# A change to a kernel

A Trainium2 kernel in raw Bass. Each change is traced through the code before it is run; then its result is given, and at the end why.

## The inputs

From the reference program:

~~~python
kernel_name = 'mk_sandwich_d1_jaxref_r4_fd27de'
_drawn_inputs = setup_inputs
def setup_inputs(seed: int=0):
    np.random.seed(seed)
    _w = jnp.asarray
    def _L0_attn_setup():
        import jax, jax.numpy as jnp
        import numpy as np
        key = jax.random.key(seed)
        k1, k2, k3 = jax.random.split(key, 3)
        B, L, D = (8, 1024, 256)
        s = 1.0 / np.sqrt(D)
        return {'x': jax.random.normal(k1, (B, L, D), dtype=jnp.float32), 'Wg': jax.random.normal(k2, (D, D), dtype=jnp.float32) * s, 'bg': jnp.zeros((D,), dtype=jnp.float32), 'Wo': jax.random.normal(k3, (D, D), dtype=jnp.float32) * s, 'bo': jnp.zeros((D,), dtype=jnp.float32)}
    _L0_attn_in = _L0_attn_setup()
    def _L0_ffn_setup():
        import jax, jax.numpy as jnp
        import numpy as np
        E = 8
        C = 320
        D = 256
        H = 1024
        B, S = (4, 512)
        key = jax.random.key(seed)
        ks = jax.random.split(key, 12)
        sc = 0.02
        return {'input': jax.random.normal(ks[0], (B, S, D), jnp.float32), 'router_w': jax.random.normal(ks[1], (D, E), jnp.float32) * sc, 'router_b': jnp.zeros((E,), jnp.float32), 'w1': jax.random.normal(ks[2], (E, D, H), jnp.float32) * sc, 'b1': jnp.zeros((E, H), jnp.float32), 'w2': jax.random.normal(ks[3], (E, H, D), jnp.float32) * sc, 'b2': jnp.zeros((E, D), jnp.float32), 'ow1': jax.random.normal(ks[4], (D, H), jnp.float32) * sc, 'ob1': jnp.zeros((H,), jnp.float32), 'ow2': jax.random.normal(ks[5], (H, D), jnp.float32) * sc, 'ob2': jnp.zeros((D,), jnp.float32)}
    _L0_ffn_in = _L0_ffn_setup()
    _d = {'L0_attn_x': _L0_attn_in['x'], 'L0_attn_Wg': _L0_attn_in['Wg'], 'L0_attn_bg': _L0_attn_in['bg'], 'L0_attn_Wo': _L0_attn_in['Wo'], 'L0_attn_bo': _L0_attn_in['bo'], 'L0_ffn_router_w': _L0_ffn_in['router_w'], 'L0_ffn_router_b': _L0_ffn_in['router_b'], 'L0_ffn_w1': _L0_ffn_in['w1'], 'L0_ffn_b1': _L0_ffn_in['b1'], 'L0_ffn_w2': _L0_ffn_in['w2'], 'L0_ffn_b2': _L0_ffn_in['b2'], 'L0_ffn_ow1': _L0_ffn_in['ow1'], 'L0_ffn_ob1': _L0_ffn_in['ob1'], 'L0_ffn_ow2': _L0_ffn_in['ow2'], 'L0_ffn_ob2': _L0_ffn_in['ob2']}
    _x0 = _d['L0_attn_x']
    _d['L0_attn_x'] = jax.random.normal(jax.random.fold_in(jax.random.key(seed), 1), (16, 1024, 256), dtype=_x0.dtype)
    del _x0
    return _d
def setup_inputs(seed=0):
    import zlib
    import numpy as np
    out = dict(_drawn_inputs(seed))
    spreads = {'L0_attn_bg': (0.0, 0.1),
     'L0_attn_bo': (0.0, 0.1),
     'L0_ffn_router_b': (0.0, 0.1),
     'L0_ffn_b1': (0.0, 0.1),
     'L0_ffn_b2': (0.0, 0.1),
     'L0_ffn_ob1': (0.0, 0.1),
     'L0_ffn_ob2': (0.0, 0.1)}
    factors = {}
    for name, (base, spread) in spreads.items():
        noise = np.random.default_rng([zlib.crc32(name.encode()), seed]).standard_normal(out[name].shape)
        drawn = base * np.exp(spread * noise) if base else spread * noise
        out[name] = jnp.asarray(drawn.astype(out[name].dtype))
    for name, factor in factors.items():
        out[name] = (out[name] * factor).astype(out[name].dtype)
    return out
~~~

## The kernel

This version passes the check below. Parts that the changes do not touch are left out, as marked.

~~~python
from contextlib import ExitStack
import concourse.bass as bass
from concourse import mybir
ALU = mybir.AluOpType
ACT = mybir.ActivationFunctionType
F32 = mybir.dt.float32
F32R = mybir.dt.float32r
BF16 = mybir.dt.bfloat16
I32 = mybir.dt.int32
AX_X = mybir.AxisListType.X
P = 128
D = 256
DC = D // P
H = 1024
HC = H // P
E = 8
C = 320
TG = 4
GT = TG * P
ROW = D + 3
PITCH = 260
ET = -(-C // P)
EPS = 1e-5
NOWHERE = 1.0e6
TIE = 2.0 ** -25
def grp(i, u, k):
    return i + (u + k) // 2, (u + k) % 2
def cnt(g, n, k):
    return g[0] * (2 * n) + (g[1] * n + k)
def landed(g, n=1):
    return g[0] * (16 * n) + 16 * n
def live(g, n):
    return not isinstance(g[0], int) or 0 <= 2 * g[0] + g[1] < n
def sure(g):
    return C // P if isinstance(g[0], int) and 2 * g[0] + g[1] == 0 else 0
def sandwich_kernel(nc, x, Wg, bg, Wo, bo, router_w, router_b, w1, b1, w2, b2, ow1, ob1, ow2, ob2, out):
    B, L, _ = x.shape
    N = B * L
    NG = N // GT
    assert L == 2 * GT and Wg.shape == (D, D) and w1.shape == (E, D, H)
    out_rows = out.rearrange("b l d -> (b l) d")
    with ExitStack() as ctx:
# ... lines 43 to 48 left out
        xbuf = nc.dram_tensor("xbuf", [E * C, ROW], F32).ap()
        stage = sb("stage", [P, 2, 2048])
        WgT = [sb(f"WgT_{p}", [P, DC, D], F32R) for p in ("hi", "lo")]
        WoT = [sb(f"WoT_{p}", [P, DC, D], F32R) for p in ("hi", "lo")]
        rw = sb("rw", [P, DC, 2 * E], F32R)
        rw_raw = sb("rw_raw", [P, DC, E])
        W1 = [[sb(f"W1_{p}{v}", [P, DC, H], F32R) for p in ("hi", "lo")] for v in range(2)]
        W2 = [[sb(f"W2_{p}{v}", [P, HC, D], F32R) for p in ("hi", "lo")] for v in range(2)]
        bias_rows = sb("bias_rows", [P, P])
        biasT = sb("biasT", [P, P])
        neg_bg = sb("neg_bg", [P, DC])
        bo_b = sb("bo_b", [P, D])
        ob2_b = sb("ob2_b", [P, D])
        b2_b = sb("b2_b", [P, E, D])
        rb_b = sb("rb_b", [P, E])
        OB1 = E * HC
        BG = OB1 + HC
# ... lines 66 to 70 left out
        mhalf = sb("mhalf", [P, TG])
# ... lines 72 to 74 left out
        xin = [sb(f"xin{v}", [P, TG, D]) for v in range(2)]
        xe = [xin[v][:].rearrange("p t d -> p (t d)")[:, 0:ET * PITCH].rearrange("p (t d) -> p t d", d=PITCH)
              for v in range(2)]
        tok = sb("tok", [P, TG, D])
        ngx = sb("ngx", [P, DC, GT])
        xnT_hi = sb("xnT_hi", [P, DC, GT], F32R)
        xnT_lo = sb("xnT_lo", [P, DC, GT], F32R)
        keep = sb("keep", [P, DC, GT])
        hst = [sb(f"hst{v}", [P, DC, GT]) for v in range(2)]
        hst_hi = sb("hst_hi", [P, DC, GT], F32R)
        hst_lo = sb("hst_lo", [P, DC, GT], F32R)
        att = sb("att", [P, TG, D])
        x1 = [sb(f"x1_{v}", [P, TG, PITCH]) for v in range(2)]
        tok2 = sb("tok2", [P, TG, D])
        xfT_hi = sb("xfT_hi", [P, DC, GT], F32R)
        xfT_lo = sb("xfT_lo", [P, DC, GT], F32R)
# ... lines 91 to 96 stand in the diff
        mv = [sb(f"mv{k}", [P, TG, 2]) for k in range(4)]
        veps = [sb(f"veps{k}", [P, TG]) for k in range(4)]
        nmean = [sb(f"nmean{k}", [P, TG]) for k in range(4)]
        rstd = {k: sb(f"rstd{k}", [P, TG]) for k in (0, 1, 3)}
        nmr = {k: sb(f"nmr{k}", [P, TG]) for k in (0, 1, 3)}
        lgT = sb("lgT", [2 * E, GT])
        lg = [sb(f"lg{k}", [P, TG, E]) for k in range(3)]
# ... lines 104 to 109 left out
        rk = [sb(f"rk{k}", [P, TG, E]) for k in range(4)]
        slot = sb("slot", [P, TG])
        idx = [sb(f"idx{v}", [P, TG], I32) for v in range(2)]
        oidx = [sb(f"oidx{v}", [P, ET], I32) for v in range(2)]
        psT = ctx.enter_context(nc.psum_tensor("psT", [P, DC, GT], F32))
        psA = ctx.enter_context(nc.psum_tensor("psA", [P, 2, GT], F32))
        psH = ctx.enter_context(nc.psum_tensor("psH", [P, 2, GT], F32))
# ... lines 117 to 122 stand in the diff
        s_x_in = sems("s_x_in")
        s_xbuf0 = sem("s_xbuf0")
        s_w = {n: sem(f"s_w_{n}") for n in ("wg", "wo", "rw", "ow", "bias", "bcast", "b2")}
        s_const = sem("s_const")
        s_held = sem("s_held")
        s_held_pe = sem("s_held_pe")
        s_held_v = sem("s_held_v")
# ... lines 130 to 141 left out
        s_st = [sem(f"s_st{k}") for k in range(4)]
        s_ag = [sem(f"s_ag{k}") for k in range(4)]
        s_ve = [sem(f"s_ve{k}") for k in range(4)]
        s_rs = [sem(f"s_rs{k}") for k in range(4)]
        s_nm = [sem(f"s_nm{k}") for k in range(4)]
# ... lines 147 to 176 left out
        s_hid_hi = sem("s_hid_hi")
        s_hid_lo = sem("s_hid_lo")
        s_l2 = sem("s_l2")
        s_y = sem("s_y")
        s_z = sem("s_z")
        s_out = sem("s_out")
# ... lines 183 to 185 left out
        s_we_lo = sem("s_we_lo")
        s_xe = sems("s_xe")
        s_oidx = sem("s_oidx")
        s_pre = sem("s_pre")
        s_fin = sems("s_fin")
        s_tail_z = sem("s_tail_z")
        s_tail_out = sem("s_tail_out")
        EL1 = cnt((NG // 2, 0), HC, 0)
# ... lines 194 to 199 left out
        def _(sp):
# ... lines 201 to 210 left out
            sp.dma_start(bias_rows[0:OB1, :], b1.rearrange("e (j p) -> (e j) p", p=P)).then_inc(s_w["bias"], 16)
            sp.dma_start(bias_rows[OB1:BG, :], ob1.rearrange("(j p) -> j p", p=P)).then_inc(s_w["bias"], 16)
            sp.dma_start(bias_rows[BG:BG + DC, :], bg.rearrange("(j p) -> j p", p=P)).then_inc(s_w["bias"], 16)
            load((0, 1))
            for dst, src in ((bo_b[:], bo), (ob2_b[:], ob2), (rb_b[:], router_b)):
                sp.dma_start(dst, src.partition_broadcast(P)).then_inc(s_w["bcast"], 16)
# ... lines 217 to 219 left out
            sp.dma_start(b2_b[:], b2.partition_broadcast(P)).then_inc(s_w["b2"], 16)
            sp.wait_ge(s_const, 1)
            sp.dma_start(xbuf.rearrange("(n p) c -> p n c", p=P),
                         zrow[:].unsqueeze(1).to_broadcast([P, E * C // P, ROW])).then_inc(s_xbuf0, 16)
# ... lines 224 to 229 left out
            def store(g):
                i, v = g
                t0 = sure(g)
                sp.wait_ge(s_out, cnt(g, 1, 1))
# ... lines 234 to 256 left out
            def load_rows(e):
                i, v = e
                ei = i * 2 + v
# ... lines 260 to 263 left out
                sp.dma_start(xe[v][0:C - full, C // P, 0:ROW], rows[full:C]).then_inc(s_xe[v], 16)
            sp.wait_ge(s_we_hi, 4)
            sp.wait_ge(s_we_lo, 4)
# ... lines 267 to 272 left out
            sp.wait_ge(s_we_lo, 8)
            load_w2((0, 1))
            def estep(i, u):
# ... lines 276 to 279 left out
                sp.wait_ge(s_we_lo, cnt(nxt, 8, 4))
# ... lines 281 to 284 left out
                sp.wait_ge(s_we_lo, cnt(nxt, 8, 8))
# ... lines 286 to 292 left out
        def _(pool):
# ... lines 294 to 306 left out
            pool.iota(id_int[:], pattern=[[GT, 2], [P, TG]], base=0, channel_multiplier=1).then_inc(s_const, 1)
            pool.wait_ge(s_const, 1)
            for v in range(2):
                pool.tensor_copy(x1[v][:, :, D:D + 1], id_int[:, v, :].unsqueeze(2)).then_inc(s_id, 1)
            def deviation(k, g, n, extra=0, t0=0):
                pool.wait_ge(s_ve[k], cnt(g, 1, 1) + extra)
                pool.tensor_tensor(rstd[k][:, t0:n], veps[k][:, t0:n], mhalf[:, t0:n], ALU.pow).then_inc(s_rs[k], 1)
                pool.wait_ge(s_rs[k], cnt(g, 1, 1) + extra)
                pool.tensor_tensor(nmr[k][:, t0:n], nmean[k][:, t0:n], rstd[k][:, t0:n], ALU.mult).then_inc(s_nm[k], 1)
            def norm0(g):
                i, v = g
                deviation(0, g, TG)
                pool.wait_ge(s_nm[0], cnt(g, 1, 1))
                pool.wait_ge(s_T0, cnt(g, 2, 0))
                pool.sem_inc(s_held, 1)
                for t in range(TG):
                    last = pool.tensor_scalar(tok[:, t, :], xin[v][:, t, :], rstd[0][:, t:t + 1], nmr[0][:, t:t + 1],
                                              ALU.mult, ALU.add)
                last.then_inc(s_tok, 1)
            def dispatch(g, tiles):
                i, v = g
                pool.wait_ge(s_nm[2], cnt(g, 1, 1))
                pool.wait_ge(s_idx, cnt(g, 1, 1))
                pool.sem_inc(s_held, 1)
                for t in tiles:
                    pool.indirect_dma_start(out=xbuf, out_offset=bass.IndirectOffsetOnAxis(idx[v][:, t:t + 1], 0),
                                            in_=x1[v][:, t, 0:ROW], in_offset=None, bounds_check=E * C - 1,
                                            oob_is_err=False).then_inc(s_scat[v], 16)
            def renumber(g):
                i, v = g
                if live(grp(i, v, -2), NG):
                    pool.wait_ge(s_scat[v], landed(grp(i, v, -2), TG))
                    pool.sem_inc(s_held, 1)
                    pool.tensor_scalar(x1[v][:, :, D:D + 1], x1[v][:, :, D:D + 1], float(2 * GT), None, ALU.add)\
                        .then_inc(s_id, 1)
            def deviation2(g):
                i, v = g
                pool.wait_ge(s_ve[2], cnt(g, 1, 1))
                pool.tensor_tensor(x1[v][:, :, D + 1:D + 2], veps[2][:].unsqueeze(2), mhalf[:].unsqueeze(2), ALU.pow)\
                    .then_inc(s_rs[2], 1)
                pool.wait_ge(s_rs[2], cnt(g, 1, 1))
                pool.tensor_tensor(x1[v][:, :, D + 2:D + 3], nmean[2][:].unsqueeze(2), x1[v][:, :, D + 1:D + 2], ALU.mult)\
                    .then_inc(s_nm[2], 1)
            def norm2(g):
# ... lines 351 to 354 left out
                pool.wait_ge(s_nm[2], cnt(g, 1, 1))
                pool.wait_ge(s_T1, cnt(g, 2, 0))
                pool.sem_inc(s_held, 1)
                for t in range(TG):
                    last = pool.tensor_scalar(tok2[:, t, :], x1[v][:, t, 0:D], x1[v][:, t, D + 1:D + 2],
                                              x1[v][:, t, D + 2:D + 3], ALU.mult, ALU.add)
                last.then_inc(s_tok2, 1)
            def state_lo(g):
                i, v = g
                pool.wait_ge(s_wo, cnt(g, 2, 0))
                for c in range(DC):
                    pool.wait_ge(s_h_hi, cnt(g, 2, c + 1))
                    pool.tensor_tensor(hst_lo[:, c, :], hst[v][:, c, :], hst_hi[:, c, :].bitcast(F32), ALU.subtract)\
                        .then_inc(s_h_lo, 1)
            def step(i, u):
                prev, now, nxt, far = grp(i, u, -1), grp(i, u, 0), grp(i, u, 1), grp(i, u, 2)
                if live(prev, NG):
                    deviation(3, prev, TG, t0=sure(prev))
                if live(far, NG):
                    norm0(far)
                if live(nxt, NG):
                    deviation(1, nxt, TG)
# ... lines 377 to 386 left out
            deviation(1, (0, 0), TG)
# ... lines 388 to 397 left out
            def keep_rows(e):
                i, v = e
                if live(grp(i, v, -2), E):
                    pool.wait_ge(s_out, cnt(grp(i, v, -2), 1, 1) + NG)
                    pool.wait_ge(s_oidx, cnt(grp(i, v, -2), 1, 1))
                else:
                    pool.wait_ge(s_scat[v], landed((NG // 2 - 1, v), TG))
                    pool.wait_ge(s_out, cnt((NG // 2 - 1, v), 1, 1))
                pool.wait_ge(s_tok2, cnt(e, 1, 1) + NG)
                pool.sem_inc(s_held, 1)
                pool.tensor_copy(x1[v][:, 0:ET, 0:D + 1], xe[v][:, 0:ET, 0:D + 1]).then_inc(s_pre, 1)
            def rows_of(e):
                i, v = e
                pool.wait_ge(s_pre, cnt(e, 1, 1))
                if live(grp(i, v, -2), E):
# ... lines 413 to 432 stand in the diff
                    deviation(3, prev, ET, NG)
                if live(prev, E):
                    rows_of(prev)
                if live(nxt, E):
                    keep_rows(nxt)
                if live(prev, E):
                    store_rows(prev)
            last_group, last_expert = (NG // 2 - 1, 1), (E // 2 - 1, 1)
            keep_rows((0, 0))
            deviation(3, last_group, TG)
            keep_rows((0, 1))
            for v in range(2):
                pool.wait_ge(s_st_out[v], landed((NG // 2 - 1, 0)))
            estep(0, 1)
            with pool.Fori(1, E // 2 - 1) as i:
                for u in range(2):
                    estep(i, u)
# ... lines 450 to 457 stand in the diff
        def _(act):
            act.wait_ge(s_warm, 1)
            act.activation(warm[:], warm[:], ACT.Sigmoid)
            for n, W in enumerate((WgT, WoT)):
                act.wait_ge(s_wT, n + 1)
# ... lines 463 to 475 stand in the diff
                for t in range(TG):
                    last = act.activation(att[:, t, :], att[:, t, :], ACT.Identity, bias=nmr[1][:, t:t + 1],
                                          scale=rstd[1][:, t:t + 1])
                last.then_inc(s_u, 1)
            def norm3(g, n, base=0, t0=0):
                act.wait_ge(s_nm[3], cnt(g, 1, 1) + base)
                act.wait_ge(s_y, cnt(g, 2, 2) + 2 * base)
                for t in range(t0, n):
                    last = act.activation(ysb[:, t, :], ysb[:, t, :], ACT.Identity, bias=nmr[3][:, t:t + 1],
                                          scale=rstd[3][:, t:t + 1])
                last.then_inc(s_z, 1)
            def xn_hi(g):
                act.wait_ge(s_gate, cnt(g, 2, 0))
                for c in range(DC):
                    act.wait_ge(s_T0, cnt(g, 2, c + 1))
                    act.activation(xnT_hi[:, c, :], psT[:, c, :], ACT.Copy).then_inc(s_xn_hi, 1)
            def sigmoid(g):
                act.wait_ge(s_scan, cnt(g, 2, 0))
                for c in range(DC):
                    act.wait_ge(s_gate, cnt(g, 2, c + 1))
                    act.activation(keep[:, c, :], psA[:, c, :], ACT.Sigmoid, bias=neg_bg[:, c:c + 1], scale=-1.0)\
                        .then_inc(s_keep, 1)
            def state_hi(g):
                i, v = g
                act.wait_ge(s_wo, cnt(g, 2, 0))
                for c in range(DC):
                    act.wait_ge(s_scan, cnt(g, 2, c + 1))
                    act.activation(hst_hi[:, c, :], hst[v][:, c, :], ACT.Copy).then_inc(s_h_hi, 1)
            def xf_hi(g, n, base=0):
                act.wait_ge(s_l1, cnt(g, HC, 0) + HC * base)
                act.wait_ge(s_lgT, cnt(g, 1, 0) if not base else NG)
                for c in range(DC):
                    act.wait_ge(s_T1, cnt(g, 2, c + 1) + 2 * base)
                    act.activation(xfT_hi[:, c, 0:n], psT[:, c, 0:n], ACT.Copy).then_inc(s_xf_hi, 1)
            def logits_out(g):
                act.wait_ge(s_lgT, cnt(g, 1, 1))
                act.wait_ge(s_lg, cnt(g, 1, 0))
                act.activation(lgT[:], logitsT, ACT.Copy).then_inc(s_lgT_sb, 1)
            def weights_hi(e, j):
# ... lines 515 to 518 left out
                dst = (W1, W2)[m][v][0][:].rearrange("p a b -> p (a b)")
                act.activation(dst[:, q * 512:(q + 1) * 512], stage[:, m, q * 512:(q + 1) * 512], ACT.Copy)\
                    .then_inc(s_we_hi, 1)
            def step(i, u):
                now, nxt, far = grp(i, u, 0), grp(i, u, 1), grp(i, u, 2)
                run, up, ahead = live(now, NG), live(nxt, NG), live(far, NG)
                def hidden(js):
                    if run:
                        for j in js:
                            relu(now, j, GT, biasT[:, OB1 + j:OB1 + j + 1], at=sure(now) * P)
# ... lines 529 to 534 left out
                if live(grp(i, u, -1), NG):
                    norm3(grp(i, u, -1), TG, t0=sure(grp(i, u, -1)))
# ... lines 537 to 549 left out
                if up:
                    xf_hi(nxt, GT)
# ... lines 552 to 558 left out
            act.activation(rw[:, :, 0:E], rw_raw[:], ACT.Copy).then_inc(s_rw_hi, 1)
            xn_hi((0, 1))
            act.wait_ge(s_w["ow"], 32)
            for m, W in enumerate((W1, W2)):
                for q in range(2):
                    dst = W[1][0][:].rearrange("p a b -> p (a b)")
                    act.activation(dst[:, q * 1024:(q + 1) * 1024], stage[:, m, q * 1024:(q + 1) * 1024], ACT.Copy)\
# ... lines 566 to 568 left out
            xf_hi((0, 0), GT)
# ... lines 570 to 572 left out
            with act.Fori(1, NG // 2 - 1) as i:
                for u in range(2):
                    step(i, u)
            for u in range(2):
                step(NG // 2 - 1, u)
            def estep(i, u):
                prev, now, nxt = grp(i, u, -1), grp(i, u, 0), grp(i, u, 1)
# ... lines 580 to 586 stand in the diff
                        else:
                            norm3((NG // 2 - 1, 1), TG)
                    if more:
                        if j == 0:
                            act.wait_ge(s_l2, cnt(now, HC, 0) + EL1)
                        if j == HC - 1:
                            xf_hi(nxt, C, NG)
                        weights_hi(nxt, j)
            xf_hi((0, 0), C, NG)
# ... lines 596 to 603 left out
        def _(dve):
# ... lines 605 to 607 left out
            def read_rows(k, src, n, t0=0):
                for t in range(t0, n):
                    last = dve.bn_stats(st[k][:, t, :], src(t))
                last.then_inc(s_st[k], 1)
            def moments(k, g, n, base=0, t0=0):
                dve.wait_ge(s_st[k], cnt(g, 1, 1) + base)
                dve.sem_inc(s_held_v, 1)
                for t in range(t0, n):
                    last = dve.bn_aggr(mv[k][:, t, :], st[k][:, t, :])
                last.then_inc(s_ag[k], 1)
                dve.wait_ge(s_nm[k], cnt(g, 1, 0) + base)
                dve.wait_ge(s_ag[k], cnt(g, 1, 1) + base)
                dve.tensor_scalar(veps[k][:, t0:n].unsqueeze(2), mv[k][:, t0:n, 1:2], EPS, None, ALU.add)
                dve.tensor_scalar(nmean[k][:, t0:n].unsqueeze(2), mv[k][:, t0:n, 0:1], -1.0, None, ALU.mult)\
                    .then_inc(s_ve[k], 1)
# ... lines 623 to 632 left out
            def xn_lo(g):
                dve.wait_ge(s_gate, cnt(g, 2, 0))
                for c in range(DC):
                    dve.wait_ge(s_xn_hi, cnt(g, 2, c + 1))
                    dve.tensor_tensor(xnT_lo[:, c, :], psT[:, c, :], xnT_hi[:, c, :].bitcast(F32), ALU.subtract)\
                        .then_inc(s_xn_lo, 1)
            def recurrence(g):
# ... lines 640 to 642 left out
                for c in range(DC):
                    dve.wait_ge(s_keep, cnt(g, 2, c + 1))
                    dve.scalar_tensor_tensor(out=ngx[:, c, :], in0=keep[:, c, :], scalar=-1.0, in1=psT[:, c, :],
                                             op0=ALU.add, op1=ALU.mult).then_inc(s_ngx, 1)
# ... lines 647 to 649 left out
                    carry = hst[0][:, c, GT - 1:GT] if v == 1 else 0.0
                    dve.tensor_tensor_scan(hst[v][:, c, :], keep[:, c, :], ngx[:, c, :], carry, ALU.mult,
                                           ALU.subtract).then_inc(s_scan, 1)
            def attended(g):
                for a in range(2):
                    dve.wait_ge(s_wo, cnt(g, 2, a + 1))
                    dve.tensor_tensor(att[:, 2 * a:2 * a + 2, :], psA_t[:, 2 * a:2 * a + 2, :],
                                      bo_b[:].unsqueeze(1).to_broadcast([P, 2, D]), ALU.add).then_inc(s_att, 1)
# ... lines 658 to 660 left out
            def residual1(g):
                i, v = g
                if live(grp(i, v, -2), NG):
                    dve.wait_ge(s_scat[v], landed(grp(i, v, -2), TG))
                    dve.wait_ge(s_out, cnt(grp(i, v, -2), 1, 1))
                dve.wait_ge(s_u, cnt(g, 1, 1))
                dve.tensor_tensor(x1[v][:, :, 0:D], att[:], xin[v][:], ALU.add).then_inc(s_x1, 1)
            def residual2(g):
# ... lines 669 to 672 left out
                t0 = sure(g)
                dve.tensor_tensor(outt[v][:, t0:TG, :], ysb[:, t0:TG, :], x1[v][:, t0:TG, 0:D], ALU.add)\
                    .then_inc(s_out, 1)
            def read_rows2a(g):
                dve.wait_ge(s_x1, cnt(g, 1, 1))
                read_rows(2, lambda t: x1[g[1]][:, t, 0:D], TG)
# ... lines 679 to 681 left out
            def xf_lo(g, n, base=0):
                for c in range(DC):
                    dve.wait_ge(s_xf_hi, cnt(g, 2, c + 1) + 2 * base)
                    dve.tensor_tensor(xfT_lo[:, c, 0:n], psT[:, c, 0:n], xfT_hi[:, c, 0:n].bitcast(F32),
                                      ALU.subtract).then_inc(s_xf_lo, 1)
            def choose(g):
# ... lines 688 to 690 left out
                dve.tensor_tensor(lg[0][:], logits[:, :, 0:E], rb_b[:].unsqueeze(1).to_broadcast([P, TG, E]), ALU.add)\
                    .then_inc(s_rt, 1)
                link(1)
                dve.tensor_tensor(lg[1][:], logits[:, :, E:2 * E], lg[0][:], ALU.add).then_inc(s_rt, 1)
# ... lines 695 to 697 left out
                dve.tensor_tensor(lg[2][:], lg[1][:], lmax[:].unsqueeze(2).to_broadcast([P, TG, E]), ALU.subtract)\
                    .then_inc(s_rt, 1)
                link(4)
                dve.scalar_tensor_tensor(out=cand[:], in0=lg[2][:], scalar=-TIE,
                                         in1=first[:].unsqueeze(1).to_broadcast([P, TG, E]), op0=ALU.is_ge,
                                         op1=ALU.mult).then_inc(s_rt, 1)
# ... lines 704 to 710 left out
            def place(g):
# ... lines 712 to 715 left out
                dve.tensor_tensor(rk[0][:], ranks, row0[:].unsqueeze(1).to_broadcast([P, TG, E]), ALU.add)
                dve.tensor_scalar(rk[1][:], ranks, C + 0.5, NOWHERE, ALU.is_ge, ALU.mult)
                dve.tensor_reduce(seen_g[:], oh[:].rearrange("p t e -> p e t"), AX_X, ALU.add).then_inc(s_sl, 1)
                link(1)
                dve.tensor_tensor(rk[2][:], rk[0][:], rk[1][:], ALU.add).then_inc(s_sl, 1)
                dve.tensor_tensor(seen[:], seen[:], seen_g[:], ALU.add).then_inc(s_seen, 1)
                link(2)
                dve.tensor_tensor(rk[3][:], rk[2][:], oh[:], ALU.mult).then_inc(s_sl, 1)
                link(3)
                dve.tensor_reduce(slot[:], rk[3][:], AX_X, ALU.add).then_inc(s_sl, 1)
                link(4)
# ... lines 727 to 736 stand in the diff
                    dve.wait_ge(s_out, cnt(g, 1, 0) + base)
                if t0:
                    dve.tensor_tensor(ysb[:, t0:n, :], psY_t[:, t0:n, :], bias.to_broadcast([P, n - t0, D]), ALU.add)\
                        .then_inc(s_y, 2)
                    return
                for a in range(2):
                    k = min(n - 2 * a, 2)
                    dve.tensor_tensor(ysb[:, 2 * a:2 * a + k, :], psY_t[:, 2 * a:2 * a + k, :],
                                      bias.to_broadcast([P, k, D]), ALU.add).then_inc(s_y, 1)
            def read_rows3(g, n, base=0, t0=0):
                dve.wait_ge(s_y, cnt(g, 2, 2) + 2 * base)
                read_rows(3, lambda t: ysb[:, t, :], n, t0)
            def stats3(g, n, base=0, t0=0):
                read_rows3(g, n, base, t0)
                moments(3, g, n, base, t0)
            def weights_lo(e, j):
                i, v = e
                m, q = j // 4, j % 4
                hi = (W1, W2)[m][v][0][:].rearrange("p a b -> p (a b)")[:, q * 512:(q + 1) * 512]
                dst = (W1, W2)[m][v][1][:].rearrange("p a b -> p (a b)")[:, q * 512:(q + 1) * 512]
                dve.wait_ge(s_we_hi, cnt(e, 8, j + 1))
                dve.tensor_tensor(dst, stage[:, m, q * 512:(q + 1) * 512], hi.bitcast(F32), ALU.subtract)\
                    .then_inc(s_we_lo, 1)
            def norm2(g, src, n, base=0):
# ... lines 761 to 763 left out
                else:
                    dve.wait_ge(s_nm[2], cnt(g, 1, 1))
                dve.wait_ge(s_T1, cnt(g, 2, 0) + 2 * base)
                for t in range(n):
                    last = dve.tensor_scalar(tok2[:, t, :], src[v][:, t, 0:D], src[v][:, t, D + 1:D + 2],
                                             src[v][:, t, D + 2:D + 3], ALU.mult, ALU.add)
                last.then_inc(s_tok2, 1)
            def residual3(e):
                i, v = e
                dve.wait_ge(s_pre, cnt(e, 1, 1))
                dve.wait_ge(s_z, cnt(e, 1, 1) + NG)
                if live(grp(i, v, -2), E):
                    dve.wait_ge(s_fin[v], landed(grp(i, v, -2), ET))
# ... lines 777 to 792 stand in the diff
                def low(*js):
                    if run:
                        for j in js:
                            lo(now, j, GT, at=sure(now) * P)
                if not up:
                    choose(now)
                    low(0)
# ... lines 800 to 822 left out
                else:
                    if up:
                        norm2(nxt, x1, TG)
# ... lines 826 to 828 left out
                if run and not up:
                    norm2((0, 0), xe, ET, NG)
# ... lines 831 to 834 left out
                if up:
                    xf_lo(nxt, GT)
                if live(next_x, NG):
                    moments(0, next_x, TG)
                if run and not up:
                    xf_lo((0, 0), C, NG)
                if run:
                    result(now, ob2_b[:].unsqueeze(1), TG, t0=sure(now))
                if run and up:
                    stats3(now, TG, t0=sure(now))
            def overflow_lo(m):
                W = (W1, W2)[m]
                for q in range(2):
                    hi = W[1][0][:].rearrange("p a b -> p (a b)")[:, q * 1024:(q + 1) * 1024]
                    dst = W[1][1][:].rearrange("p a b -> p (a b)")[:, q * 1024:(q + 1) * 1024]
                    dve.wait_ge(s_ow_hi, 2 * m + q + 1)
                    dve.tensor_tensor(dst, stage[:, m, q * 1024:(q + 1) * 1024], hi.bitcast(F32), ALU.subtract)\
                        .then_inc(s_ow_lo, 1)
            stats0((0, 0))
            for n, W in enumerate((WgT, WoT)):
                dve.wait_ge(s_wT_hi, n + 1)
                dve.tensor_tensor(W[1][:], psA_t[:, 2 * n:2 * n + 2, :], W[0][:].bitcast(F32), ALU.subtract)\
                    .then_inc(s_wT_lo, 1)
            dve.wait_ge(s_biasT, 1)
            dve.tensor_scalar(neg_bg[:], biasT[:, BG:BG + DC], -1.0, None, ALU.mult).then_inc(s_biasT, 1)
# ... lines 860 to 863 left out
            dve.tensor_tensor(rw[:, :, E:2 * E], rw_raw[:], rw[:, :, 0:E].bitcast(F32), ALU.subtract).then_inc(s_rw_lo, 1)
# ... lines 865 to 873 left out
            xf_lo((0, 0), GT)
# ... lines 875 to 877 left out
                step(0, u)
            with dve.Fori(1, NG // 2 - 2) as i:
                for u in range(2):
                    step(i, u)
            for u in range(4):
                step(*grp(NG // 2 - 2, u, 0))
            last_group = (NG // 2 - 1, 1)
# ... lines 885 to 891 stand in the diff
                        else:
                            read_rows3(last_group, TG)
                    if j == 1:
                        if live(prev, E):
                            moments(3, prev, ET, NG)
                        else:
                            moments(3, last_group, TG)
                    if j == 4:
                        if live(prev, E):
                            residual3(prev)
                        else:
                            residual2(last_group)
                    if live(nxt, E):
                        if j == 2:
                            norm2(nxt, xe, ET, NG)
# ... lines 907 to 914 stand in the diff
                for u in range(2):
# ... lines 916 to 922 stand in the diff
            pe.wait_ge(s_const, 1)
            for n, (name, raw) in enumerate((("wg", outt[0]), ("wo", outt[1]))):
                pe.wait_ge(s_w[name], 16)
                for c in range(DC):
                    for a in range(DC):
                        last = pe.transpose(psA_t[:, 2 * n + c, a * P:(a + 1) * P], raw[:, a, c * P:(c + 1) * P],
                                            ident[:])
                last.then_inc(s_wT, 1)
            pe.wait_ge(s_w["bias"], 48)
            pe.transpose(psH[:, 0, 0:P], bias_rows[:], ident[:]).then_inc(s_wT, 1)
            def split_product(dst, w, ws, r, rs, k, last_k):
                w_hi, w_lo = w[0][ws], w[1][ws]
                r_hi, r_lo = r[0][rs], r[1][rs]
                pe.matmul(dst, w_hi, r_hi, start=(k == 0), stop=False)
                pe.matmul(dst, w_hi, r_lo, start=False, stop=False)
                return pe.matmul(dst, w_lo, r_hi, start=False, stop=(k == last_k))
            ALL = slice(None)
            def transposes0(g):
# ... lines 941 to 944 left out
                for c in range(DC):
                    for t in range(TG):
                        last = pe.transpose(psT[:, c, t * P:(t + 1) * P], tok[:, t, c * P:(c + 1) * P], ident[:])
                    last.then_inc(s_T0, 1)
            def gate(g):
# ... lines 950 to 957 left out
                for m in range(DC):
                    for k in range(DC):
                        last = split_product(psA[:, m, :], WgT, (ALL, k, slice(m * P, (m + 1) * P)),
                                             (xnT_hi, xnT_lo), (ALL, k, ALL), k, DC - 1)
                    last.then_inc(s_gate, 1)
            def project(g):
# ... lines 964 to 966 left out
                for t in range(TG):
                    for k in range(DC):
                        last = split_product(psA_t[:, t, :], (hst_hi, hst_lo), (ALL, k, slice(t * P, (t + 1) * P)),
                                             WoT, (ALL, k, ALL), k, DC - 1)
                    if t % 2:
                        last.then_inc(s_wo, 1)
            def transposes1(g, n, base=0):
# ... lines 974 to 984 left out
                for c in range(DC):
                    for t in range(n):
                        last = pe.transpose(psT[:, c, t * P:(t + 1) * P], tok2[:, t, c * P:(c + 1) * P], ident[:])
                    last.then_inc(s_T1, 1)
            def route(g):
                for k in range(DC):
                    pe.matmul(logitsT, rw[:, k, :], xfT_hi[:, k, :], start=(k == 0), stop=False)
                for k in range(DC):
                    last = pe.matmul(logitsT[0:E], rw[:, k, 0:E], xfT_lo[:, k, :], start=False, stop=(k == DC - 1))
                last.then_inc(s_lgT, 1)
            def logits_by_token(g):
                pe.wait_ge(s_lgT_sb, cnt(g, 1, 1))
                pe.sem_inc(s_held_pe, 1)
                for t in range(TG):
                    last = pe.transpose(logits[:, t, :], lgT[:, t * P:(t + 1) * P], ident[0:2 * E, 0:2 * E])
                last.then_inc(s_lg, 1)
            def rank(g):
# ... lines 1002 to 1006 left out
                pe.matmul(ranks, ones[:], seen[:].unsqueeze(1).to_broadcast([P, TG, E]), start=False, stop=False)
                for k in range(1, TG):
                    last = pe.matmul(ranks[:, k:TG, :], ones[:], oh[:, 0:TG - k, :], start=False, stop=(k == TG - 1))
                last.then_inc(s_rank, 1)
            def layer1(g, j, n, w, base=0, at=0):
                pe.wait_ge(s_hid, cnt(g, HC, max(j - 1, 0)) + base)
                for k in range(DC):
# ... lines 1014 to 1030 stand in the diff
                if run:
                    pe.wait_ge(s_xf_hi, cnt(now, 2, 2))
                    pe.wait_ge(s_xf_lo, cnt(now, 2, 2))
                if run and not up:
                    route(now)
                    layer1(now, 0, GT, W1[1])
                    logits_by_token(now)
                    layer1(now, 1, GT, W1[1])
                elif run:
                    layer1(now, 0, GT, W1[1], at=sure(now) * P)
                    route(now)
                    layer1(now, 1, GT, W1[1], at=sure(now) * P)
# ... lines 1043 to 1045 left out
                for j in range(2, HC):
                    if run:
                        layer1(now, j, GT, W1[1], at=sure(now) * P)
                        if j == 2 and live(grp(i, u, -1), NG):
                            pe.wait_ge(s_y, cnt(now, 2, 0))
                    if j == 3 and ahead:
                        transposes0(far)
                    if run:
                        if j == (3 if up else 2):
                            rank(now)
                        layer2(now, j - 2, TG, W2[1], t0=sure(now))
# ... lines 1057 to 1060 left out
                elif run:
                    transposes1((0, 0), ET, NG)
                if run:
                    layer2(now, HC - 2, TG, W2[1], t0=sure(now))
                    layer2(now, HC - 1, TG, W2[1], t0=sure(now))
# ... lines 1066 to 1077 left out
            with pe.Fori(1, NG // 2 - 1) as i:
                for u in range(2):
                    step(i, u)
            for u in range(2):
                step(NG // 2 - 1, u)
            def estep(i, u):
                now, nxt = grp(i, u, 0), grp(i, u, 1)
# ... lines 1085 to 1090 stand in the diff
                    if j == HC - 1 and live(nxt, E):
                        transposes1(nxt, ET, NG)
                    if j >= 2:
                        if j == 2:
                            pe.wait_ge(s_y, cnt(now, 2, 0) + 2 * NG)
                            pe.wait_ge(s_we_lo, cnt(now, 8, 8))
                        layer2(now, j - 2, ET, W2[u], EL1)
# ... lines 1098 to 1120 left out
~~~

## The check

Each version is built for the chip and then run in the instruction-level simulator with its race detector on. The run must end, and the outputs must be finite and agree with the reference within bounds. A version can fail by a data race, a semaphore race, a deadlock, NaN or inf, wrong values, a read of memory that it has not written, or a refusal by the build. The simulator fills memory that was never written with NaN and refuses most reads of bytes that still belong to an earlier tile.

## Change 1, to the kernel above

~~~diff
--- before.py
+++ after.py
@@ -91,6 +91,11 @@
         hid = [sb(f"hid{v}", [P, GT]) for v in range(2)]
         hid_hi = [sb(f"hid_hi{r}", [P, GT], F32R) for r in range(4)]
         hid_lo = [sb(f"hid_lo{r}", [P, GT], F32R) for r in range(4)]
+        late = [W1[0][p][:].rearrange("p c h -> p (c h)") for p in range(2)]
+        def hid_of(j, p, tail=False):
+            if tail and j >= 4:
+                return late[p][:, (j - 4) * GT:(j - 3) * GT]
+            return (hid_hi, hid_lo)[p][j % 4]
         ysb = sb("ysb", [P, TG, D])
         outt = [sb(f"outt{v}", [P, TG, D]) for v in range(2)]
         st = [sb(f"st{k}", [P, TG, 6]) for k in range(4)]
@@ -117,6 +122,7 @@
         psY = ctx.enter_context(nc.psum_tensor("psY", [P, 2, GT], F32))
         psA_t = psA[:].rearrange("p a (t d) -> p (a t) d", d=D)
         psY_t = psY[:].rearrange("p a (t d) -> p (a t) d", d=D)
+        last_sum = (psY_t[:, 0, :], psA_t[:, 0, :], psY_t[:, 2, :])
         logitsT = psT[0:2 * E, 0, :]
         logits = psT[:, 1, 0:TG * 2 * E].rearrange("p (t e) -> p t e", t=TG)
         ranks = psA[:, 1, 0:TG * E].rearrange("p (t e) -> p t e", t=TG)
@@ -413,20 +419,29 @@
                     pool.wait_ge(s_fin[v], landed(grp(i, v, -2), ET))
                 pool.sem_inc(s_held, 1)
                 pool.tensor_copy(oidx[v][:].unsqueeze(2), x1[v][:, 0:ET, D:D + 1]).then_inc(s_oidx, 1)
+            def store_tile(v, t):
+                n = min(P, C - t * P)
+                pool.indirect_dma_start(out=out_rows, out_offset=bass.IndirectOffsetOnAxis(oidx[v][0:n, t:t + 1], 0),
+                                        in_=outt[v][0:n, t, :], in_offset=None, bounds_check=N - 1,
+                                        oob_is_err=False).then_inc(s_fin[v], 16)
             def store_rows(e):
                 i, v = e
-                tail = not live(grp(*e, 1), E)
-                if not tail:
-                    pool.wait_ge(s_out, cnt(e, 1, 1) + NG)
+                pool.wait_ge(s_out, cnt(e, 1, 1) + NG)
                 pool.wait_ge(s_oidx, cnt(e, 1, 1))
                 pool.sem_inc(s_held, 1)
                 for t in range(ET):
-                    n = min(P, C - t * P)
-                    if tail:
-                        pool.wait_ge(s_tail_out, t + 1)
-                    pool.indirect_dma_start(out=out_rows, out_offset=bass.IndirectOffsetOnAxis(oidx[v][0:n, t:t + 1], 0),
-                                            in_=outt[v][0:n, t, :], in_offset=None, bounds_check=N - 1,
-                                            oob_is_err=False).then_inc(s_fin[v], 16)
+                    store_tile(v, t)
+            def last_deviation(t):
+                e, c = (E // 2 - 1, 1), slice(t, t + 1)
+                pool.wait_ge(s_ve[3], cnt(e, 1, 1) + NG + t)
+                pool.tensor_tensor(rstd[3][:, c], veps[3][:, c], mhalf[:, c], ALU.pow).then_inc(s_rs[3], 1)
+                pool.wait_ge(s_rs[3], cnt(e, 1, 1) + NG + t)
+                pool.tensor_tensor(nmr[3][:, c], nmean[3][:, c], rstd[3][:, c], ALU.mult).then_inc(s_nm[3], 1)
+            def last_store(t):
+                pool.wait_ge(s_oidx, cnt((E // 2 - 1, 1), 1, 1))
+                pool.wait_ge(s_tail_out, t + 1)
+                pool.sem_inc(s_held, 1)
+                store_tile(1, t)
             def estep(i, u):
                 prev, nxt = grp(i, u, -1), grp(i, u, 1)
                 if live(prev, E):
@@ -450,8 +465,12 @@
             for u in range(2):
                 estep(E // 2 - 1, u)
             rows_of(last_expert)
-            deviation(3, last_expert, ET, NG)
-            store_rows(last_expert)
+            last_deviation(0)
+            last_deviation(1)
+            last_store(0)
+            last_deviation(2)
+            last_store(1)
+            last_store(2)
             for v in range(2):
                 pool.wait_ge(s_fin[v], landed((E // 2 - 1, 0), ET))
         @block.scalar
@@ -463,13 +482,14 @@
                 act.activation(W[0][:], psA_t[:, 2 * n:2 * n + 2, :], ACT.Copy).then_inc(s_wT_hi, 1)
             act.wait_ge(s_wT, 3)
             act.activation(biasT[:], psH[:, 0, 0:P], ACT.Copy).then_inc(s_biasT, 1)
-            def relu(g, j, n, bias, base=0, at=0):
+            def relu(g, j, n, bias, base=0, at=0, tail=False):
                 act.wait_ge(s_l1, cnt(g, HC, j + 1) + base)
                 act.wait_ge(s_hid_lo, cnt(g, HC, max(j - 1, 0)) + base)
                 act.activation(hid[j % 2][:, at:n], psH[:, j % 2, at:n], ACT.Relu, bias=bias).then_inc(s_hid, 1)
                 act.wait_ge(s_hid, cnt(g, HC, j + 1) + base)
-                act.wait_ge(s_l2, cnt(g, HC, max(j - 3, 0)) + base)
-                act.activation(hid_hi[j % 4][:, at:n], hid[j % 2][:, at:n], ACT.Copy).then_inc(s_hid_hi, 1)
+                if not tail:
+                    act.wait_ge(s_l2, cnt(g, HC, max(j - 3, 0)) + base)
+                act.activation(hid_of(j, 0, tail)[:, at:n], hid[j % 2][:, at:n], ACT.Copy).then_inc(s_hid_hi, 1)
             def norm1(g):
                 act.wait_ge(s_nm[1], cnt(g, 1, 1))
                 act.wait_ge(s_att, cnt(g, 2, 2))
@@ -580,7 +600,9 @@
                 more = live(nxt, E)
                 for j in range(HC):
                     col = (now[0] * 2 + now[1]) * HC + j
-                    relu(now, j, C, biasT[:, bass.ds(col, 1)], EL1)
+                    if not more and j == 0:
+                        act.wait_ge(s_l2, cnt(now, HC, 0) + EL1)
+                    relu(now, j, C, biasT[:, bass.ds(col, 1)], EL1, tail=not more)
                     if j == 3:
                         if live(prev, E):
                             norm3(prev, ET, NG)
@@ -727,10 +749,10 @@
                 if live(grp(i, v, -2), NG):
                     dve.wait_ge(s_scat[v], landed(grp(i, v, -2), TG))
                 dve.tensor_copy(idx[v][:], slot[:]).then_inc(s_idx, 1)
-            def lo(g, j, n, base=0, at=0):
+            def lo(g, j, n, base=0, at=0, tail=False):
                 dve.wait_ge(s_hid_hi, cnt(g, HC, j + 1) + base)
-                dve.tensor_tensor(hid_lo[j % 4][:, at:n], hid[j % 2][:, at:n], hid_hi[j % 4][:, at:n].bitcast(F32),
-                                  ALU.subtract).then_inc(s_hid_lo, 1)
+                dve.tensor_tensor(hid_of(j, 1, tail)[:, at:n], hid[j % 2][:, at:n],
+                                  hid_of(j, 0, tail)[:, at:n].bitcast(F32), ALU.subtract).then_inc(s_hid_lo, 1)
             def result(g, bias, n, base=0, t0=0):
                 dve.wait_ge(s_l2, cnt(g, HC, HC) + HC * base)
                 if base or live(grp(g[0], g[1], -1), NG):
@@ -777,16 +799,35 @@
                 dve.sem_inc(s_held_v, 1)
                 dve.tensor_tensor(outt[v][:, 0:ET, :], ysb[:, 0:ET, :], x1[v][:, 0:ET, 0:D], ALU.add)\
                     .then_inc(s_out, 1)
+            def last_result(e, t):
+                dve.wait_ge(s_l2, cnt(e, HC, 2 + t + 1) + EL1)
+                dve.tensor_tensor(ysb[:, t, :], last_sum[t], b2_b[:, e[0] * 2 + e[1], :], ALU.add).then_inc(s_y, 1)
+                dve.wait_ge(s_y, cnt(e, 2, 0) + 2 * NG + t + 1)
+                dve.bn_stats(st[3][:, t, :], ysb[:, t, :]).then_inc(s_st[3], 1)
+                dve.wait_ge(s_st[3], cnt(e, 1, 1) + NG + t)
+                dve.bn_aggr(mv[3][:, t, :], st[3][:, t, :]).then_inc(s_ag[3], 1)
+                dve.wait_ge(s_ag[3], cnt(e, 1, 1) + NG + t)
+                dve.tensor_scalar(veps[3][:, t:t + 1], mv[3][:, t, 1:2], EPS, None, ALU.add)
+                dve.tensor_scalar(nmean[3][:, t:t + 1], mv[3][:, t, 0:1], -1.0, None, ALU.mult).then_inc(s_ve[3], 1)
+            def last_out(e, t):
+                i, v = e
+                dve.wait_ge(s_nm[3], cnt(e, 1, 1) + NG + t)
+                dve.tensor_scalar(ysb[:, t, :], ysb[:, t, :], rstd[3][:, t:t + 1], nmr[3][:, t:t + 1], ALU.mult,
+                                  ALU.add).then_inc(s_tail_z, 1)
+                dve.wait_ge(s_tail_z, t + 1)
+                dve.tensor_tensor(outt[v][:, t, :], ysb[:, t, :], x1[v][:, t, 0:D], ALU.add).then_inc(s_tail_out, 1)
             def last_rows(e):
                 i, v = e
-                dve.wait_ge(s_nm[3], cnt(e, 1, 1) + NG)
+                dve.wait_ge(s_out, cnt(e, 1, 0) + NG)
+                dve.wait_ge(s_nm[3], cnt(e, 1, 0) + NG)
+                last_result(e, 0)
+                last_result(e, 1)
                 dve.wait_ge(s_pre, cnt(e, 1, 1))
                 dve.wait_ge(s_fin[v], landed(grp(i, v, -2), ET))
-                for t in range(ET):
-                    dve.tensor_scalar(ysb[:, t, :], ysb[:, t, :], rstd[3][:, t:t + 1], nmr[3][:, t:t + 1], ALU.mult,
-                                      ALU.add).then_inc(s_tail_z, 1)
-                    dve.wait_ge(s_tail_z, t + 1)
-                    dve.tensor_tensor(outt[v][:, t, :], ysb[:, t, :], x1[v][:, t, 0:D], ALU.add).then_inc(s_tail_out, 1)
+                last_out(e, 0)
+                last_result(e, 2)
+                last_out(e, 1)
+                last_out(e, 2)
             def step(i, u):
                 now, nxt, far = grp(i, u, 0), grp(i, u, 1), grp(i, u, 2)
                 run, up, ahead = live(now, NG), live(nxt, NG), live(far, NG)
@@ -885,7 +926,7 @@
             def estep(i, u):
                 prev, now, nxt = grp(i, u, -1), grp(i, u, 0), grp(i, u, 1)
                 for j in range(HC):
-                    lo(now, j, C, EL1)
+                    lo(now, j, C, EL1, tail=not live(nxt, E))
                     if j == 0:
                         if live(prev, E):
                             read_rows3(prev, ET, NG)
@@ -907,8 +948,9 @@
                         if j == HC - 1:
                             xf_lo(nxt, C, NG)
                         weights_lo(nxt, j)
-                ei = now[0] * 2 + now[1]
-                result(now, b2_b[:, bass.ds(ei, 1), :], ET, NG)
+                if live(nxt, E):
+                    ei = now[0] * 2 + now[1]
+                    result(now, b2_b[:, bass.ds(ei, 1), :], ET, NG)
             for u in range(2):
                 estep(0, u)
             with dve.Fori(1, E // 2 - 1) as i:
@@ -916,7 +958,6 @@
                     estep(i, u)
             for u in range(2):
                 estep(E // 2 - 1, u)
-            stats3((E // 2 - 1, 1), ET, NG)
             last_rows((E // 2 - 1, 1))
         @block.tensor
         def _(pe):
@@ -1014,17 +1055,19 @@
                     last = split_product(psH[:, j % 2, at:n], w, (ALL, k, slice(j * P, (j + 1) * P)),
                                          (xfT_hi, xfT_lo), (ALL, k, slice(at, n)), k, DC - 1)
                 last.then_inc(s_l1, 1)
-            def layer2(g, j, n, w, base=0, t0=0):
+            def layer2(g, j, n, w, base=0, t0=0, tail=False):
                 pe.wait_ge(s_hid_lo, cnt(g, HC, j + 1) + base)
                 for t in range(t0, n):
                     tile = (ALL, slice(t * P, (t + 1) * P))
-                    hi, lo_ = hid_hi[j % 4][tile], hid_lo[j % 4][tile]
-                    pe.matmul(psY_t[:, t, :], hi, w[0][:, j, :], start=(j == 0 and t % 2 == 0), stop=False,
+                    hi, lo_ = hid_of(j, 0, tail)[tile], hid_of(j, 1, tail)[tile]
+                    dst = last_sum[t] if tail else psY_t[:, t, :]
+                    pe.matmul(dst, hi, w[0][:, j, :], start=(j == 0 and (tail or t % 2 == 0)), stop=False,
                               skip_group_check=True)
-                    pe.matmul(psY_t[:, t, :], hi, w[1][:, j, :], start=False, stop=False, skip_group_check=True)
-                    last = pe.matmul(psY_t[:, t, :], lo_, w[0][:, j, :], start=False, stop=(j == HC - 1),
-                                     skip_group_check=True)
-                last.then_inc(s_l2, 1)
+                    pe.matmul(dst, hi, w[1][:, j, :], start=False, stop=False, skip_group_check=True)
+                    last = pe.matmul(dst, lo_, w[0][:, j, :], start=False, stop=(j == HC - 1), skip_group_check=True)
+                if not tail:
+                    last.then_inc(s_l2, 1)
+                return last
             def step(i, u):
                 now, nxt, far = grp(i, u, 0), grp(i, u, 1), grp(i, u, 2)
                 run, up, ahead = live(now, NG), live(nxt, NG), live(far, NG)
@@ -1085,6 +1128,20 @@
                 pe.wait_ge(s_we_lo, cnt(now, 8, 4))
                 pe.wait_ge(s_xf_hi, cnt(now, 2, 2) + 2 * NG)
                 pe.wait_ge(s_xf_lo, cnt(now, 2, 2) + 2 * NG)
+                if not live(nxt, E):
+                    for j in range(HC):
+                        layer1(now, j, C, W1[u], EL1)
+                        if j == 3:
+                            pe.wait_ge(s_y, cnt(now, 2, 0) + 2 * NG)
+                            pe.wait_ge(s_we_lo, cnt(now, 8, 8))
+                            layer2(now, 0, ET, W2[u], EL1, tail=True).then_inc(s_l2, 1)
+                        if j == 5:
+                            layer2(now, 1, ET, W2[u], EL1, tail=True).then_inc(s_l2, 1)
+                    for t in range(ET):
+                        for j in range(2, HC):
+                            last = layer2(now, j, t + 1, W2[u], EL1, t0=t, tail=True)
+                        last.then_inc(s_l2, 1)
+                    return
                 for j in range(HC + 2):
                     if j < HC:
                         layer1(now, j, C, W1[u], EL1)
~~~

### Trace

1. The hunks in order.
 - `late` views W1[0] hi/lo as [P, 2048], and `hid_of` picks the hidden buffer.
 - `last_sum` names three PSUM slices.
 - Pool: `store_tile` and `last_store` replace the tail branch of `store_rows`, and `last_deviation` is new.
 - Pool end: a new order of deviations and stores.
 - ACT: `relu` takes `tail`. `estep` waits on s_l2 at j = 0 of the last expert.
 - DVE: `lo` takes `tail`. `last_result`, `last_out` and `last_rows` are new or rewritten. `result` is skipped for the last expert and `stats3` is removed.
 - PE: `layer2` takes `tail` and returns its last matmul. The last expert gets its own loop.

2. Which expert takes the tail path? E = 8. `grp(3, 0, 1)` = (3,1), and 2*3+1 = 7 < 8 is live. `grp(3, 1, 1)` = (4,0) gives 8, not live. Inside the Fori, i is not an int, so `live` is True. Only (3,1) is tail, on ACT, DVE and PE alike, and it uses W1[1] and W2[1].

3. Is W1[0] free when `late` is written? Its last weights serve expert (3,0); `weights_hi(nxt, j)` in estep (3,0) writes W1[1], and (3,1) has no next. The slices run from (4-4)*512 to (7-3)*512 = 2048, which is exactly 2*1024. PE reads W1[0] in layer1 of (3,0). ACT waits `s_l2 >= cnt(now, HC, 0) + EL1`, that is, every layer2 of (3,0); those matmuls follow all its layer1 matmuls, and the Trainium skill's TensorE page says matmuls complete in program order. DVE writes late[1] only after s_hid_hi, which ACT raises after that wait. Closed.

4. With `act.wait_ge(s_l2, cnt(g, HC, max(j - 3, 0)) + base)` gone for the tail, can hid_hi[0..3] be overwritten under a reader? The j = 0 wait covers expert (3,0)'s reads. Inside the tail, j = 0..3 use ring slots 0..3 once and j = 4..7 use `late`, so no slot is reused. hid_lo inherits the order through s_hid_hi. hid[j % 2] still waits on s_hid_lo at j-1, and psH on s_hid at j-1.

5. Columns past C: ACT and DVE write 0:320 of each slice, while tile t = 2 reads 256:384 as the stationary operand. In `late`, columns 320:384 still hold W1[0] hi and lo values, written in full for expert (3,0) and finite. They affect output partitions 64..127 of tile 2 only, since each stationary column feeds one output row. `store_tile` uses n = min(128, 320-256) = 64, so those rows never leave. Bias, variance plus EPS and the power stay finite on small weights. Neither never-written memory nor wrong output follows.

6. PSUM: psY_t[:, 0] is bank 0 of psY, psA_t[:, 0] is bank 0 of psA, psY_t[:, 2] is bank 1 of psY. With `start=(j == 0 and (tail or t % 2 == 0))`, each of three banks gets one start at j = 0 and none later. The PSUM page warns that a second first_mm in one bank and quadrant clears the other group's bits; here no two groups share a bank. While DVE reads tile 0, PE writes psA bank 0; while DVE reads tile 1, PE writes psY bank 1. Nothing collides.

7. Who used those banks before? psY was read by `result((3,0))`; PE waits `s_y >= cnt(now, 2, 0) + 2 * NG` before layer2 j = 0. psA was last read by `attended` and `place` of the groups. PE's later waits on DVE counters (s_xf_lo, s_y, s_we_lo for experts) come after those reads in DVE's order. Closed.

8. s_l2 in the tail, relative to cnt(e, HC, 0)+EL1: j = 0 makes 1, j = 1 makes 2, then t = 0, 1, 2 make 3, 4, 5. `last_result` waits for 2+t+1 = 3, 4, 5. No printed line waits for 8 of the last expert: `result` is guarded by `live(nxt, E)`, and the relu wait is skipped. PE's increments are in order, so each value has one meaning.

9. Counters of slot 3. Before the tail, s_st, s_ag, s_ve, s_rs and s_nm stand at NG+7. The tail adds one per t and waits for NG+8+t on each. s_y stands at 2NG+14 and the wait is 2NG+14+t+1. s_out waits for NG+7, which `residual3((3,0))` supplies at j = 4 on DVE itself. `store_rows` now always waits on s_out, but it is no longer called for (3,1), which never raises it.

10. Do the shared small buffers collide? DVE rewrites veps and nmean columns after `s_nm[3] >= NG+7`, so Pool has finished `deviation(3, (3,0))`. Within the tail, Pool reads column t while DVE writes t+1: disjoint bytes. Pool rewrites rstd and nmr, which ACT's `norm3((3,0))` read; ACT raised s_z, residual3 waited on it, and s_ve follows. The same s_z orders ACT's ysb writes before `last_result(e, 0)`.

11. DVE same-engine reads after writes: ysb to bn_stats via s_y, st to bn_aggr via s_st, mv to veps via s_ag, normalised ysb to the add via s_tail_z. The VectorE page says the drain alone does not make such a read safe; each pair here has a wait. In `last_out`, the ysb rewrite follows bn_stats whose s_st was waited.

12. Deadlock by hand. DVE: res0, res1, out0, res2, out1, out2. Pool: dev0, dev1, store0, dev2, store1, store2. dev1 needs res1; out0 needs dev0; store0 needs out0; dev2 needs res2; out1 needs dev1, already issued. No cycle. PE at j = 3 needs hid_lo 1 and the previous result, neither depending on later PE work. layer1(7) needs s_hid 6, whose chain through ACT norm3 and DVE residual3 needs only (3,0)'s deviation. Pool issues that deviation at the start of its last estep.

13. Stores: `last_rows` waits s_pre for x1 and s_fin[1] at landed((2,1), 3) = 144 before outt[1] is touched; removed waits are kept. Three scatters bring s_fin[1] to 192, the final wait. oidx is waited through s_oidx in `last_store`. The s_held changes meet no printed wait; the left-out ends of the blocks are not visible.

14. Operands: b2_b[:, 7, :], last_sum[t] and ysb[:, t, :] are all [P, 256], with one PSUM input. `late` keeps F32R, bitcast to F32 for the subtraction as hid_hi was. PSUM is read by DVE only, never by Pool.

15. No fault was found. The riskiest new access is the overwrite of W1[0] by `late`, closed by `act.wait_ge(s_l2, cnt(now, HC, 0) + EL1)`. The forecast is a pass, with residual doubt on the lines left out.

Verdict before the run: it passes the check (chance of passing: 88 in 100).

### Result

The version passed the check. It also gave the right result on a Trainium2 chip.

## Why change 1 passed

A near version failed with a data race:

~~~text
PsumBankConflict: PSUM bank conflict (core 0): DVE READ(psY) and the earlier PE WRITE(psY) both use PSUM bank 6, partitions 0-31, and nothing orders them: the earlier instruction is PE instruction #7639 and engine DVE is only synchronized with PE instructions through #7621.
Prior Instruction I-6307 :  PE Matmult out=[dt.float32@psY_set+256:[[1024, 128], [1, 256]]] in=[dt.float32r@W2_hi1_set+1792:[[2048, 128], [1, 256]], dt.float32r@W1_lo0_set+1664:[[2048, 128], [1, 128]]] start_tensor_calc=False stop_tensor_calc=True tile_size=(128, 128) tile_position=(0, 0)  update:S[s_l2]++1
[cut]
~~~

From that version to this one:

~~~diff
--- before.py
+++ after.py
@@ -123,4 +123,5 @@
         psA_t = psA[:].rearrange("p a (t d) -> p (a t) d", d=D)
         psY_t = psY[:].rearrange("p a (t d) -> p (a t) d", d=D)
+        last_sum = (psY_t[:, 0, :], psA_t[:, 0, :], psY_t[:, 2, :])
         logitsT = psT[0:2 * E, 0, :]
         logits = psT[:, 1, 0:TG * 2 * E].rearrange("p (t e) -> p t e", t=TG)
@@ -801,5 +802,5 @@
             def last_result(e, t):
                 dve.wait_ge(s_l2, cnt(e, HC, 2 + t + 1) + EL1)
-                dve.tensor_tensor(ysb[:, t, :], psY_t[:, t, :], b2_b[:, e[0] * 2 + e[1], :], ALU.add).then_inc(s_y, 1)
+                dve.tensor_tensor(ysb[:, t, :], last_sum[t], b2_b[:, e[0] * 2 + e[1], :], ALU.add).then_inc(s_y, 1)
                 dve.wait_ge(s_y, cnt(e, 2, 0) + 2 * NG + t + 1)
                 dve.bn_stats(st[3][:, t, :], ysb[:, t, :]).then_inc(s_st[3], 1)
@@ -1060,9 +1061,9 @@
                     tile = (ALL, slice(t * P, (t + 1) * P))
                     hi, lo_ = hid_of(j, 0, tail)[tile], hid_of(j, 1, tail)[tile]
-                    pe.matmul(psY_t[:, t, :], hi, w[0][:, j, :], start=(j == 0 and t % 2 == 0), stop=False,
+                    dst = last_sum[t] if tail else psY_t[:, t, :]
+                    pe.matmul(dst, hi, w[0][:, j, :], start=(j == 0 and (tail or t % 2 == 0)), stop=False,
                               skip_group_check=True)
-                    pe.matmul(psY_t[:, t, :], hi, w[1][:, j, :], start=False, stop=False, skip_group_check=True)
-                    last = pe.matmul(psY_t[:, t, :], lo_, w[0][:, j, :], start=False, stop=(j == HC - 1),
-                                     skip_group_check=True)
+                    pe.matmul(dst, hi, w[1][:, j, :], start=False, stop=False, skip_group_check=True)
+                    last = pe.matmul(dst, lo_, w[0][:, j, :], start=False, stop=(j == HC - 1), skip_group_check=True)
                 if not tail:
                     last.then_inc(s_l2, 1)
@@ -1134,7 +1135,7 @@
                             pe.wait_ge(s_y, cnt(now, 2, 0) + 2 * NG)
                             pe.wait_ge(s_we_lo, cnt(now, 8, 8))
-                            layer2(now, 0, ET, W2[u], EL1)
+                            layer2(now, 0, ET, W2[u], EL1, tail=True).then_inc(s_l2, 1)
                         if j == 5:
-                            layer2(now, 1, ET, W2[u], EL1)
+                            layer2(now, 1, ET, W2[u], EL1, tail=True).then_inc(s_l2, 1)
                     for t in range(ET):
                         for j in range(2, HC):
~~~

The tail finishes the output tiles one at a time: PE raises s_l2 after each t, and DVE's `last_result(e, t)` reads that tile while PE still accumulates the next. Tiles 0 and 1 of psY_t are 256 fp32 columns each, so both sit in one 2 KiB bank.

The near version had that layout. Its message names the PE write `psY_set+256` (tile 1) with stop set, `W2_hi1_set+1792` (7*256, so j = 7) and `W1_lo0_set+1664` (3*512+128, the late buffer of j = 7, t = 1). DVE is synchronised only through #7621, which is 18 instructions earlier: six j times three matmuls, tile 1's whole last run. So the DVE read is likely `last_result(e, 0)`.

The line that keeps this right is `last_sum = (psY_t[:, 0, :], psA_t[:, 0, :], psY_t[:, 2, :])`, used by both the matmuls' `dst` and DVE's read. Tile 1 moves to psA's first bank and tile 2 is in psY's second, so the bank being read is never the one being written. `start=(j == 0 and (tail or t % 2 == 0))` gives the moved tile its own first_mm.

The rule comes from the message and the Trainium skill's PSUM page: guard by bank and quadrant, not by address.

The trace in hindsight. Step 6 decided it: three separate banks, the read bank never the written one. Step 3 is false in "those matmuls follow all its layer1 matmuls": PE's loop issues layer2 of j - 2 right after layer1 of j, so layer2 0 to 4 of (3,0) come before its layer1 7; only the last ones follow all of layer1, and the wait is for the last, so its conclusion holds. Step 12 is false in "through ACT norm3 and DVE residual3 needs only (3,0)'s deviation": s_hid 6 comes from relu 5, which waits for s_hid_lo 4, raised by `lo` of j = 3, before residual3 at j = 4; and residual3 also waits on s_pre and s_fin. No cycle results. Step 14 is false in "PSUM is read by DVE only": ACT reads psH in `relu`; only the `last_sum` slices are meant. The other counts hold: s_l2 3, 4, 5, s_y 2NG+14, s_fin 144 and 192. Step 13 left the ends of the blocks open; the passing run settles that for the simulator, and the correct chip result is reported separately.

To carry over. When a change lets a reader start on one accumulated tile while matmuls go on with the next, check that the two tiles lie in different 2 KiB PSUM banks, not merely in different columns, and that each bank gets its own start.
